# A change to a kernel

A Trainium2 kernel in raw Bass. Each change is traced through the code before it is run; then its result is given, and at the end why.

## The inputs

From the reference program:

~~~python
kernel_name = 'mk_decoder_postln_d1_seqx_r4_999e40'
~~~

The reference program's inputs, by name, type and shape:

~~~text
x: float32 [4, 512, 512]
itok_BxS_13_99985: int32 [4, 512]
ctx_2048: float32 [4, 512, 512]
L0_attn_Wi: float32 [512, 512]
L0_attn_Wf: float32 [512, 512]
L0_attn_Wg: float32 [512, 512]
L0_attn_Wo: float32 [512, 512]
L0_attn_g_norm_weight: float32 [512]
L0_ffn_factors: float32 [8, 512, 512]
L0_ffn_bias: float32 [512]
~~~

## The kernel

This version passes the check below. Parts that the changes do not touch are left out, as marked.

~~~python
from collections import namedtuple
from contextlib import ExitStack
import concourse.bass as bass
from concourse import mybir
ALU = mybir.AluOpType
ACT = mybir.ActivationFunctionType
F32, F32R, F16, BF16, I32 = (mybir.dt.float32, mybir.dt.float32r, mybir.dt.float16, mybir.dt.bfloat16,
                             mybir.dt.int32)
AX = mybir.AxisListType.X
P = 128
B, S, D = 4, 512, 512
KC = D // P
N_TILES = B * S // P
GT = 2
N_GROUPS = N_TILES // GT
GW = GT * P
PC = 2
N_EXPERTS = 4
# ... lines 19 to 27 left out
GUARD = 1e-5
QMAX = 127.0
MAGIC = 1.5 * 2.0 ** 23
HALF_BIAS = 1536.0
HALF_MAGIC = MAGIC + 0x6600
XS = 10
RING = 4
MERGE = 3
# ... lines 36 to 39 left out
def after(eng, sem, count):
    if count > 0:
        eng.wait_ge(sem, count)
# ... lines 43 to 51 left out
def decoder_layer(nc, x, tok, ctx_t, wf_t, wi_t, wg_t, wo_t, g_weight, factors, bias, ident_in, before_in,
# ... lines 53 to 57 left out
    W_F, W_I, W_G, W_O = range(4)
    with ExitStack() as whole:
        def sem(name):
            return whole.enter_context(nc.semaphore(name))
        def sb(name, shape, dt=F32, stack=whole):
            return stack.enter_context(nc.sbuf_tensor(name, shape, dt))
        bank_q, bank_a, bank_b, bank_c, bank_tr, bank_z, bank_y, bank_m = (
            whole.enter_context(nc.psum_tensor("bank_" + n, [P, D], F32)) for n in "q a b c tr z y m".split())
        halves_q = bank_q[:].bitcast(F16)
        with ExitStack() as as_loaded:
            c_stage = sb("c_stage", [P, N_EXPERTS * KC, D], F32, as_loaded)
            f_sum = sb("f_sum", [P, KC, D], F32, as_loaded)
        c_lo = sb("c_lo", [P, N_EXPERTS * KC, D], F32R)
# ... lines 71 to 78 left out
        minus_half = sb("minus_half", [P, GT])
        minus_one = sb("minus_one", [P, GT])
# ... lines 81 to 84 left out
        xq_t = sb("xq_t", [P, GT, KC, P], BF16)
# ... lines 86 to 90 left out
        sh_ch = sb("sh_ch", [P, 2, PC, GW])
        o_tok = sb("o_tok", [P, 2, GT, D])
        oq_t = sb("oq_t", [P, GT, KC, P], BF16)
# ... lines 94 to 103 stand in the diff
            sb(n, [P, 2, GT]) for n in ("n1_sum", "n1_mean", "n1_dev", "n1_v", "n1_d", "n1_b"))
        n2_sum, n2_mean, n2_dev, n2_v, n2_d, n2_b, n3_sum, n3_mean, n3_dev, n3_v, n3_d, n3_b = (
            sb(f"n{i}_{n}", [P, 2]) for i in (2, 3) for n in ("sum", "mean", "dev", "v", "d", "b"))
        with ExitStack() as early:
            w_stage = sb("w_stage", [P, 4, KC * D], F32, early)
            before = sb("before", [P, P], F32, early)
# ... lines 110 to 114 left out
            at_least = sb("at_least", [P, N_EXPERTS + 1, N_TILES], F32, early)
            chosen = sb("chosen", [P, N_EXPERTS, N_TILES], F32, early)
            in_tile = sb("in_tile", [P, 2, N_EXPERTS, N_TILES], F32, early)
            through = sb("through", [P, N_EXPERTS, N_TILES + 2], F32, early)
            filled = sb("filled", [P, N_EXPERTS, N_TILES + 2], F32, early)
            gain, order, number, slot_at, fills = (sb(n, [P, N_TILES + 1, N_EXPERTS], F32, early)
# ... lines 121 to 124 left out
            pos, over, shift, placed = (sb(n, [P, N_EXPERTS, N_TILES], F32, early)
                                        for n in ("pos", "over", "shift", "placed"))
            place_f = sb("place_f", [P, N_TILES], F32, early)
        c_hi = sb("c_hi", [P, N_EXPERTS * KC, D], F32R)
        a_hi, a_lo, h_hi, h_lo, m_hi, m_lo = (sb(n, [P, KC, P], F32R) for n in
# ... lines 130 to 135 left out
        s = by_name("""
            token_in before_in consts_in numbers_in ident_in gw bias factor0 w0 w1 w2 w3 ctx0 ctx1 ctx2 ctx3
# ... lines 138 to 146 stand in the diff
        s_ctx = (s.ctx0, s.ctx1, s.ctx2, s.ctx3)
        s_xg = (s.xg0, s.xg1, s.xg2, s.xg3, s.xg4, s.xg5, s.xg6, s.xg7)
# ... lines 149 to 155 stand in the diff
            return 0 <= g < N_GROUPS
        def is_slot_n(n):
            return 0 <= n < N_SLOTS
        with nc.Block() as block:
            @block.sync
            def _(sp):
                def load_weights(m):
                    sp.dma_start(w_stage[:, m, :].rearrange("p (k n) -> p k n", k=KC), chunked(w_t[m])
                                 ).then_inc(s_w[m], 16)
                def load_x(g):
                    after(sp, s.r, GT * (g - XS // GT) + GT)
                    at = GT * g % XS
                    sp.dma_start(xs[:, at:at + GT, :], x_tiles[:, GT * g:GT * g + GT, :]).then_inc(s_xg[g], 16)
                def load_ctx(e):
                    sp.dma_start(c_stage[:, KC * e:KC * (e + 1), :], chunked(ctx_t[e * D:(e + 1) * D, :])
                                 ).then_inc(s_ctx[e], 16)
# ... lines 172 to 179 left out
                load_x(0)
                load_weights(W_F)
                sp.dma_start(ident[:], ident_in).then_inc(s.ident_in, 16)
                sp.dma_start(consts[:], slot_in).then_inc(s.consts_in, 16)
# ... lines 184 to 203 stand in the diff
                for n in range(1, N_SLOTS):
                    load_rows(n)
            @block.gpsimd
            def _(pool):
                pool.memset(ones[:], 1.0).then_inc(s.ones, 1)
                pool.memset(at_least[:, 0, :], 1.0).then_inc(s.fixed, 1)
                pool.memset(at_least[:, N_EXPERTS, :], 0.0).then_inc(s.fixed, 1)
                pool.memset(through[:, :, 0], 0.0).then_inc(s.fixed, 1)
                pool.memset(minus_half[:], -0.5).then_inc(s.fixed, 1)
                pool.memset(minus_one[:], -1.0).then_inc(s.fixed, 1)
# ... lines 214 to 216 left out
                links = {}
                def link(ins, chain):
# ... lines 219 to 240 stand in the diff
                    link(pool.tensor_tensor(g_t2[:], g_t1[:], g_deq[:], ALU.mult), s.gch)
                    link(pool.tensor_scalar(g_ve[:], g_t2[:], 1.0 / D, EPS, ALU.mult, ALU.add), s.gch)
                    link(pool.tensor_tensor(g_r[:], g_ve[:], minus_half[:], ALU.pow), s.gch)
                    link(pool.tensor_tensor(g_f[:, i, :], g_deq[:], g_r[:], ALU.mult), s.gch)
                def scale_o(p):
                    i = p % 2
                    pool.wait_ge(s.sqo, GT * p + GT)
                    link(pool.tensor_tensor(o_t1[:], o_ss[:, i, :], g_f[:, i, :], ALU.mult), s.och)
                    link(pool.tensor_tensor(o_t2[:], o_t1[:], g_f[:, i, :], ALU.mult), s.och)
                    link(pool.tensor_scalar(o_ve[:], o_t2[:], 1.0 / D, EPS, ALU.mult, ALU.add), s.och)
                    link(pool.tensor_tensor(o_r[:], o_ve[:], minus_half[:], ALU.pow), s.och)
                    link(pool.tensor_tensor(o_fr[:], g_f[:, i, :], o_r[:], ALU.mult), s.och)
                    pool.wait_ge(s.mxo, GT * p + GT)
                    link(pool.tensor_tensor(o_mf[:], o_max[:, i, :], o_fr[:], ALU.mult), s.och)
# ... lines 255 to 264 stand in the diff
                def weight_ready(m):
                    pool.wait_ge(s.wclip, m + 1)
                    pool.tensor_scalar(w_q[:, m, KC // 2:, :].rearrange("p k n -> p (k n)"),
                                       w_stage[:, m, KC // 2 * D:], 1.0, -MAGIC, ALU.mult, ALU.add
                                       ).then_inc(s.wready_pool, 1)
                def low_of_ctx(chunks):
                    for c in chunks:
                        pool.wait_ge(s.hi, c + 1)
                        pool.tensor_tensor(c_lo[:, c, :], c_stage[:, c, :], c_hi[:, c, :].bitcast(F32),
                                           ALU.subtract).then_inc(s.split, 1)
                def add_factor(i):
                    if i == 1:
                        pool.wait_ge(s.factor0, 16)
                    else:
                        pool.wait_ge(s.facc, 16 * (i - 1))
                    pool.dma_start(f_sum[:], chunked(factors[i * D:(i + 1) * D, :]), accum_op=ALU.add
                                   ).then_inc(s.facc, 16)
# ... lines 282 to 299 left out
                def number_rows(p):
                    for j in range(GT):
                        after(pool, s_scat[j], 16 * p)
                        pool.tensor_copy(r1[:, j, D:ROW].bitcast(I32), numbers[:, GT * p + j:GT * p + j + 1]
                                         ).then_inc(s.number, 1)
                def scatter_rows(p):
                    for j in range(GT):
                        u = GT * p + j
                        pool.wait_ge(s.number, u + 1)
                        pool.wait_ge(s.x1, u + 1)
                        pool.indirect_dma_start(sorted_rows, bass.IndirectOffsetOnAxis(place[:, u:u + 1], 0), r1[:, j, :],
                                                None).then_inc(s_scat[j], 16)
                def token_of_row(n):
                    pool.wait_ge(s_rows[n % RING], 16 * (n // RING + 1))
                    pool.tensor_copy(token_of[:, n:n + 1], rows[:, n % RING, D:ROW].bitcast(I32)).then_inc(s.token, 1)
                def add_bias(n):
                    pool.wait_ge(s.tm, n + 1)
                    tile = x2[:, n % RING, :]
                    pool.tensor_tensor(tile, tile, bias_b[:], ALU.add).then_inc(s.x2b, 1)
# ... lines 319 to 324 left out
                def fill_events():
                    pool.wait_ge(s.through, N_EXPERTS)
# ... lines 327 to 344 left out
                def open_slots():
                    link(pool.tensor_scalar(slot_at[:], gain[:], -NO_SLOT, NO_SLOT, ALU.mult, ALU.add), s.route)
                    pool.tensor_tensor(slot_at[:], slot_at[:], number[:], ALU.add).then_inc(s.next_fill, 1)
                def places():
# ... lines 349 to 352 left out
                    link(pool.tensor_tensor(pos[:], pos[:], through[:, :, 0:N_TILES], ALU.add), s.route)
                    link(pool.tensor_tensor(pos[:], pos[:], in_tile[:, 0, :, :], ALU.add), s.route)
                    link(pool.tensor_scalar(over[:], pos[:], float(P), None, ALU.is_ge), s.route)
                    link(pool.tensor_tensor(shift[:], later, now, ALU.subtract), s.route)
                    link(pool.tensor_scalar(shift[:], shift[:], float(P), -float(P), ALU.mult, ALU.add), s.route)
                    link(pool.tensor_tensor(shift[:], shift[:], over[:], ALU.mult), s.route)
                    link(pool.tensor_scalar(placed[:], now, float(P), None, ALU.mult), s.route)
                    link(pool.tensor_tensor(placed[:], placed[:], pos[:], ALU.add), s.route)
                    link(pool.tensor_tensor(placed[:], placed[:], shift[:], ALU.add), s.route)
                    link(pool.tensor_tensor(placed[:], placed[:], chosen[:], ALU.mult), s.route)
                    link(pool.tensor_tensor(placed[:, 0:2, :], placed[:, 0:2, :], placed[:, 2:4, :], ALU.add), s.route)
# ... lines 364 to 416 stand in the diff
                        scale_g(g)
                    if n >= 2:
# ... lines 419 to 422 left out
                    number_rows(p)
                    if n >= 2:
                        power_3(n - 2)
                    token_of_row(n + 1)
                    power_1(p)
                    if n >= 2:
                        store(n - 2)
                    add_bias(n - 1)
# ... lines 431 to 437 stand in the diff
                        power_3(n - 3)
                    if is_slot_n(n - 2):
# ... lines 440 to 442 left out
                    if is_slot_n(n + 1):
                        token_of_row(n + 1)
# ... lines 445 to 449 left out
            def _(act):
                a = nc.scalar
                def square_x(g, j):
                    act.wait_ge(s_xg[g], 16)
                    after(act, s.xch, XCH * g)
                    a.activation(squares[:, 0, j, :], x_tile(g, j), ACT.Square, accum_out=x_ss[:, g % 2, j:j + 1]).then_inc(s.sqx, 1)
# ... lines 456 to 459 left out
                def weight_ready(m):
                    act.wait_ge(s.wclip, m + 1)
                    a.activation(flat(w_q[:, m, 0:KC // 2, :]), w_stage[:, m, 0:KC // 2 * D], ACT.Copy, bias=-MAGIC
                                 ).then_inc(s.wready, 1)
                def x_by_channel(g):
                    act.wait_ge(s.tx, g + 1)
                    after(act, s.zg, GT * g)
                    a.activation(xq_t[:].rearrange("p j k n -> p (j k n)"), halves_q, ACT.Copy, bias=-HALF_BIAS
                                 ).then_inc(s.xqt, 1)
                def max_row(g):
                    act.wait_ge(s.mcb, g + 1)
                    after(act, s.di, 2 * (g - 1))
                    a.activation(mc_row[:, g % 2, :], bank_c[:, 0:GW], ACT.Copy).then_inc(s.mce, 1)
                def tanh_f(g, c):
                    act.wait_ge(s.df, 2 * g + c + 1)
                    f = flat(t_ch[:, c, :, :])
                    a.activation(f, f, ACT.Tanh, scale=w_deq[:, W_F:W_F + 1]).then_inc(s.tanh, 1)
                def silu_i(g, c):
                    act.wait_ge(s.di, 2 * g + c + 1)
                    i = flat(i_ch[:, c, :, :])
                    a.activation(i, i, ACT.Silu, scale=w_deq[:, W_I:W_I + 1]).then_inc(s.silu, 1)
                def forget(g, c):
                    act.wait_ge(s.tanh, 2 * g + c + 1)
                    after(act, s.scan, 4 * (g - 1) + 2 * c + 2)
                    a.activation(flat(f_ch[:, c, :, :]), flat(t_ch[:, c, :, :]), ACT.Copy, bias=0.5, scale=0.5
                                 ).then_inc(s.fe, 1)
# ... lines 486 to 490 left out
                def silu_h(g, c):
                    act.wait_ge(s.scan, 4 * g + 2 * c + 2)
                    after(act, s.ts, GT * g)
                    a.activation(flat(sh_ch[:, c, :, :]), flat(h_ch[:, c, :, :]), ACT.Silu, scale=0.5
                                 ).then_inc(s.sh, 1)
                def square_o(p, j):
                    act.wait_ge(s.o, GT * p + j + 1)
                    after(act, s.o_a, p)
                    a.activation(squares[:, 2, j, :], o_tok[:, p % 2, j, :], ACT.Square, accum_out=o_ss[:, p % 2, j:j + 1]
                                 ).then_inc(s.sqo, 1)
# ... lines 501 to 518 left out
                def high_of_ctx(e, chunks):
                    act.wait_ge(s_ctx[e], 16)
                    act.wait_ge(s.wready, e + 1)
                    act.wait_ge(s.wready_pool, e + 1)
                    for c in chunks:
                        a.activation(c_hi[:, KC * e + c, :], c_stage[:, KC * e + c, :], ACT.Copy).then_inc(s.hi, 1)
                def high_of_factors():
                    act.wait_ge(s.facc, 16 * (RANK - 1))
                    for c in range(KC):
                        a.activation(f_hi[:, c, :], f_sum[:, c, :], ACT.Copy).then_inc(s.fhi, 1)
                def high(n, bank, dst, s_bank, s_free, s_done):
                    act.wait_ge(s_bank, n + 1)
                    after(act, s_free, n)
                    a.activation(flat(dst[:]), bank[:], ACT.Copy).then_inc(s_done, 1)
                def high_a(n):
                    high(n, bank_a if n > TAIL - 1 else bank_tr, a_hi, s.ta, s.z, s.tah)
# ... lines 535 to 538 left out
                def silu_z(n):
                    act.wait_ge(s.z, n + 1)
                    after(act, s.th, n)
                    a.activation(act_z[:], bank_z[:], ACT.Silu).then_inc(s.sz, 1)
# ... lines 543 to 566 left out
                square_x(0, 0)
                square_x(0, 1)
# ... lines 569 to 572 left out
                weight_ready(W_F)
                weight_sum(W_G)
                weight_ready(W_I)
# ... lines 576 to 634 stand in the diff
                    if is_group(g):
                        tanh_f(g, 0)
# ... lines 637 to 641 left out
                    high_a(n)
# ... lines 643 to 650 left out
                    if is_group(g):
                        silu_h(g, 0)
# ... lines 653 to 680 left out
                for n in range(TAIL, N_SLOTS + 3):
# ... lines 682 to 687 left out
                    if is_slot_n(n + 1):
                        high_a(n + 1)
# ... lines 690 to 698 left out
            def _(dve):
                v = nc.vector
                def max_x(g, j):
                    dve.wait_ge(s_xg[g], 16)
# ... lines 703 to 708 stand in the diff
                    for j in range(GT):
                        v.tensor_scalar(xq[:, j, :], x_tile(g, j), x_q[:, g % 2, j:j + 1], HALF_MAGIC, ALU.mult, ALU.add
                                        ).then_inc(s.qx, 1)
                def rescale(g, c, bank, dst, s_z, s_done):
                    dve.wait_ge(s_z, 2 * g + c + 1)
                    dve.wait_ge(s.mce, g + 1)
                    v.tensor_tensor(dst[:, c, :, :], bank[:].rearrange("p (a n) -> p a n", a=PC),
                                    mc_row[:, g % 2, None, :].to_broadcast([P, PC, GW]), ALU.mult).then_inc(s_done, 1)
                def rescale_f(g, c):
                    after(dve, s.fe, 2 * (g - 1) + c + 1)
                    rescale(g, c, (bank_c, bank_a)[c], t_ch, s.zf, s.df)
                def rescale_i(g, c):
                    after(dve, s.scan, 4 * (g - 1) + 2 * c + 2)
                    rescale(g, c, (bank_b, bank_c)[c], i_ch, s.zi, s.di)
                def gate_i(g, c):
                    dve.wait_ge(s.tanh, 2 * g + c + 1)
                    dve.wait_ge(s.silu, 2 * g + c + 1)
                    i = flat(i_ch[:, c, :, :])
                    v.scalar_tensor_tensor(i, flat(t_ch[:, c, :, :]), 1.0, i, ALU.subtract, ALU.mult).then_inc(s.ii, 1)
                def scans(g, c):
                    dve.wait_ge(s.fe, 2 * g + c + 1)
                    dve.wait_ge(s.ii, 2 * g + c + 1)
                    after(dve, s.sh, 2 * (g - 1) + c + 1)
                    after(dve, s.scan, 4 * (g - 1) + 2 * c + 2)
                    for i in range(PC):
                        v.tensor_tensor_scan(h_ch[:, c, i, :], f_ch[:, c, i, :], i_ch[:, c, i, :],
                                             0.0 if g % 2 == 0 else h_ch[:, c, i, GW - 1:GW], ALU.mult, ALU.subtract
                                             ).then_inc(s.scan, 1)
                def weigh_g(g, j):
                    dve.wait_ge(s.sqg, GT * g + j + 1)
                    after(dve, s.to, g - 1)
                    v.tensor_tensor(o_tok[:, g % 2, j, :], (bank_a, bank_b)[j][:], gw_b[:], ALU.mult).then_inc(s.gg, 1)
                def output(p, j):
# ... lines 742 to 744 left out
                    bank = (bank_z, bank_y)[j] if p < MERGE else (bank_a, bank_b)[j]
                    tile = o_tok[:, p % 2, j, :]
                    v.tensor_tensor(tile, tile, bank[:], ALU.mult).then_inc(s.o, 1)
# ... lines 748 to 752 left out
                def residual_1(p):
                    i = p % 2
                    dve.wait_ge(s.o_a, p + 1)
                    for j in range(GT):
# ... lines 757 to 759 left out
                        bank = (bank_m, bank_tr)[j] if p < MERGE else (bank_a, bank_b)[j]
# ... lines 761 to 765 left out
                def low_of_factors():
                    for c in range(KC):
                        dve.wait_ge(s.fhi, c + 1)
                        v.tensor_tensor(f_lo[:, c, :], f_sum[:, c, :], f_hi[:, c, :].bitcast(F32), ALU.subtract
                                        ).then_inc(s.fsplit, 1)
                def low(n, bank, hi, lo, s_hi, s_free, s_done):
                    dve.wait_ge(s_hi, n + 1)
                    after(dve, s_free, n)
                    v.tensor_tensor(flat(lo[:]), bank[:], flat(hi[:]).bitcast(F32), ALU.subtract).then_inc(s_done, 1)
# ... lines 775 to 780 left out
                def hidden(n):
                    dve.wait_ge(s.sz, n + 1)
                    v.tensor_tensor(act_z[:], bank_z[:], act_z[:], ALU.mult).then_inc(s.hid, 1)
                def residual_2(n):
# ... lines 785 to 787 left out
                    v.scalar_tensor_tensor(x2[:, n % RING, :], bank_y[:], 1.0, rows[:, n % RING, 0:D], ALU.mult, ALU.add,
# ... lines 789 to 792 left out
                def residual_3(n):
# ... lines 794 to 797 left out
                    v.scalar_tensor_tensor(r3[:, n % 2, :], bank_m[:], float(RANK) ** -0.5, x2[:, n % RING, :], ALU.mult,
                                           ALU.add, accum_out=n3_sum[:, i]).then_inc(s.r3, 1)
# ... lines 800 to 805 stand in the diff
                                    ALU.mult, ALU.max).then_inc(s.wmean, 1)
                    dve.wait_ge(s.wmean, m + 1)
                    v.reciprocal(w_scale[:, m:m + 1], w_mean[:, m:m + 1]).then_inc(s.wscale, 1)
                    v.tensor_scalar(w_deq[:, m:m + 1], w_mean[:, m:m + 1], (0.5 if m == W_F else 1.0) / QMAX, None,
                                    ALU.mult).then_inc(s.wscale, 1)
                    dve.wait_ge(s.wscale, 2 * m + 2)
                    v.tensor_scalar(w_stage[:, m, :], w_stage[:, m, :], w_scale[:, m:m + 1], 1.0, ALU.mult, ALU.min
                                    ).then_inc(s.wround, 1)
                    dve.wait_ge(s.wround, m + 1)
                    v.tensor_scalar(w_stage[:, m, :], w_stage[:, m, :], -1.0, MAGIC, ALU.max, ALU.add).then_inc(s.wclip, 1)
                def choose():
                    dve.wait_ge(s.token_in, 16)
                    for e in range(1, N_EXPERTS):
                        v.tensor_scalar(at_least[:, e, :], tokens[:], float(e * PER_EXPERT), None, ALU.is_ge
                                        ).then_inc(s.route_dve, 1)
                    dve.wait_ge(s.route_dve, N_EXPERTS - 1)
                    dve.wait_ge(s.fixed, 3)
                    v.tensor_tensor(chosen[:], at_least[:, 0:N_EXPERTS, :], at_least[:, 1:, :], ALU.subtract
                                    ).then_inc(s.chosen, 1)
                def count_tiles():
# ... lines 826 to 828 left out
                    dve.wait_ge(s.route_dve, N_EXPERTS)
                    for e in range(N_EXPERTS):
                        v.tensor_tensor_scan(through[:, e, 1:N_TILES + 1], ones[:, 0:N_TILES], in_tile[:, 1, e, :], 0.0,
                                             ALU.mult, ALU.add).then_inc(s.through, 1)
                def order_slots():
                    dve.wait_ge(s.gains, 1)
                    v.tensor_tensor_scan(order[:].rearrange("p t e -> p (t e)"), ones[:, 0:N_EVENTS],
                                         gain[:].rearrange("p t e -> p (t e)"), 0.0, ALU.mult, ALU.add).then_inc(s.orders, 1)
                def find_slots():
                    dve.wait_ge(s.numbers, 2)
                    v.tensor_reduce(event[:], diagonal[:], AX, ALU.add).then_inc(s.events, 1)
# ... lines 840 to 848 left out
                def slot_offsets():
                    dve.wait_ge(s.slot_mm, 1)
                    v.tensor_scalar(slot_off[:], bank_m[:, 0:N_SLOTS], float(KC), None, ALU.mult).then_inc(s.slot_off, 1)
                choose()
                max_x(0, 0)
                max_x(0, 1)
# ... lines 855 to 860 stand in the diff
                weight_scale(W_I)
# ... lines 862 to 867 stand in the diff
                rescale_i(0, 1)
# ... lines 869 to 874 stand in the diff
                scans(0, 1)
# ... lines 876 to 885 stand in the diff
                    rescale_f(g, 1)
                    output(p, 0)
                    output(p, 1)
                    rescale_i(g, 0)
# ... lines 890 to 906 stand in the diff
                    output(p, 0)
                    hidden(n - 1)
# ... lines 909 to 914 left out
                        rescale_i(g, 0)
                        rescale_i(g, 1)
# ... lines 917 to 926 stand in the diff
                        scans(g, 0)
                        gate_i(g, 1)
# ... lines 929 to 937 left out
                    if is_group(g + 2):
                        max_x(g + 2, 0)
                        max_x(g + 2, 1)
# ... lines 941 to 963 left out
            @block.tensor
            def _(pe):
                t = nc.tensor
                def weight_total(m):
                    pe.wait_ge(s.wabs, m + 1)
                    bank = (bank_z, bank_y, bank_tr, bank_z)[m]
                    if m == W_O:
                        pe.wait_ge(s.wmean, 1)
                    t.matmul(bank[:, 0:1], ones[:], w_sum[:, m:m + 1], start=True, stop=True).then_inc(s.wtot, 1)
                def ranks_in_tiles():
                    n = N_EXPERTS * N_TILES
                    pe.wait_ge(s.chosen, 1)
                    pe.wait_ge(s.before_in, 16)
# ... lines 977 to 980 left out
                def spread_slots():
                    pe.wait_ge(s.slot_sel, 1)
                    t.matmul(bank_m[:, 0:N_SLOTS], ones[:], is_slot[:], start=True, stop=True).then_inc(s.slot_mm, 1)
                def transpose_halves(src, s_src, count, s_done):
                    for j in range(GT):
                        pe.wait_ge(s_src, count - GT + 1 + j)
                        for c in range(KC):
# ... lines 988 to 990 left out
                def transpose_x(g):
                    transpose_halves(xq, s.qx, GT * g + GT, s.tx)
                def transpose_o(p):
                    transpose_halves(o_tok[:, p % 2, :, :], s.qo, GT * p + GT, s.to)
                def spread_max(g):
                    pe.wait_ge(s.x_mc, g + 1)
# ... lines 997 to 1000 left out
                    last.then_inc(s.mcb, 1)
                def by_channel(g, m, c, bank, s_done):
                    pe.wait_ge(s.xqt, g + 1)
# ... lines 1004 to 1012 left out
                def project_f(g):
                    pe.wait_ge(s.mce, g + 1)
# ... lines 1015 to 1019 left out
                def project_i(g):
# ... lines 1021 to 1023 left out
                    by_channel(g, W_I, 0, bank_b, s.zi)
                    pe.wait_ge(s.df, 2 * g + 1)
                    by_channel(g, W_I, 1, bank_c, s.zi)
                def project_g(g):
                    for j in range(GT):
                        pe.wait_ge((s.df, s.di)[j], 2 * g + 2 - j)
# ... lines 1030 to 1032 left out
                        for c in range(KC):
                            last = t.matmul((bank_a, bank_b)[j][:], xq_t[:, j, c, :], w_q[:, W_G, c, :], start=(c == 0),
                                            stop=(c == KC - 1))
                        last.then_inc(s.zg, 1)
                def silu_h_by_token(p):
                    pe.wait_ge(s.sh, 2 * p + 2)
                    for j in range(GT):
                        u = GT * p + j
# ... lines 1041 to 1046 stand in the diff
                            if p > MERGE:
                                pe.wait_ge(s.r, u - GT + 1)
                        for c in range(KC):
                            last = t.transpose(bank[:, c * P:(c + 1) * P], sh_ch[:, c // PC, c % PC, j * P:(j + 1) * P],
                                               ident[:])
                        last.then_inc(s.ts, 1)
                def project_back(p):
                    pe.wait_ge(s.oqt, p + 1)
                    for j in range(GT):
                        u = GT * p + j
                        if p < MERGE:
                            bank = (bank_m, bank_tr)[j]
                            after(pe, s.r, u - GT + 1)
                        else:
                            bank = (bank_a, bank_b)[j]
# ... lines 1062 to 1070 left out
                def transpose_a(n):
# ... lines 1072 to 1076 left out
                    else:
                        after(pe, s.thl, n)
                        if n == 0:
                            pe.wait_ge(s.r, GT * (MERGE - 1))
# ... lines 1081 to 1090 left out
                def product(n, bank, hi, lo, w_hi, w_lo, s_hi, s_lo, s_done):
                    pe.wait_ge(s_hi, n + 1)
                    for c in range(KC):
                        t.matmul(bank[:], hi[:, c, :], w_hi(c), start=(c == 0), stop=False)
                        t.matmul(bank[:], hi[:, c, :], w_lo(c), start=False, stop=False)
                    pe.wait_ge(s_lo, n + 1)
                    for c in range(KC):
                        last = t.matmul(bank[:], lo[:, c, :], w_hi(c), start=False, stop=(c == KC - 1))
                    last.then_inc(s_done, 1)
                def expert_product(n, bank, hi, lo, s_hi, s_lo, s_done):
                    at = pe.value_load(slot_off[0:1, n:n + 1], min_val=0, max_val=(N_EXPERTS - 1) * KC)
                    product(n, bank, hi, lo, lambda c: flat(c_hi[:, bass.ds(at + c, 1), :]),
                            lambda c: flat(c_lo[:, bass.ds(at + c, 1), :]), s_hi, s_lo, s_done)
# ... lines 1104 to 1110 stand in the diff
                def down(n):
                    after(pe, s.r2, n)
                    expert_product(n, bank_y, h_hi, h_lo, s.thh, s.thl, s.y)
                def mix(n):
                    after(pe, s.r3, n)
                    if n == 0:
                        pe.wait_ge(s.fsplit, KC)
# ... lines 1118 to 1126 left out
                project_i(0)
                project_g(0)
# ... lines 1129 to 1141 stand in the diff
                    project_g(g)
                    after(pe, s.oqt, p)
                    transpose_x(g + 1)
                    spread_max(g + 1)
                    if turn == MERGE:
                        transpose_a(0)
                    pe.wait_ge(s.xqt, g + 2)
                    transpose_o(p)
                    if turn == MERGE:
                        up(0)
                    if turn == 1:
                        pe.wait_ge(s.slot_off, 1)
                        pe.wait_ge(s.wready, W_O + 1)
                        pe.wait_ge(s.wready_pool, W_O + 1)
                    project_back(p)
                for turn in range(MERGE + 1, N_GROUPS + 1):
                    g, p, n = turn, turn - 1, 2 * turn - LEAD
# ... lines 1159 to 1164 left out
                    if n == 1:
                        pe.wait_ge(s.o, GT * MERGE)
# ... lines 1167 to 1177 left out
                    if n >= 2:
                        pe.wait_ge(s.xqt, min(g + 2, N_GROUPS))
                        transpose_m(n - 2)
                    up(n)
                    pe.wait_ge(s.xqt, min(g + 2, N_GROUPS))
# ... lines 1183 to 1240 left out
~~~

## The check

Each version is built for the chip and then run in the instruction-level simulator with its race detector on. The run must end, and the outputs must be finite and agree with the reference within bounds. A version can fail by a data race, a semaphore race, a deadlock, NaN or inf, wrong values, a read of memory that it has not written, or a refusal by the build. The simulator fills memory that was never written with NaN and refuses most reads of bytes that still belong to an earlier tile.

## Change 1, to the kernel above

~~~diff
--- before.py
+++ after.py
@@ -94,10 +94,10 @@
         r1 = sb("r1", [P, GT, ROW])
         squares = sb("squares", [P, 4, GT, D], BF16)
         w_sum, w_mean, w_scale, w_deq = (sb(n, [P, 4]) for n in ("w_sum", "w_mean", "w_scale", "w_deq"))
-        x_ss, x_max, x_mc, x_q, g_ss, g_f, o_ss, o_max, o_a = (
-            sb(n, [P, 2, GT]) for n in ("x_ss", "x_max", "x_mc", "x_q", "g_ss", "g_f", "o_ss", "o_max", "o_a"))
-        x_ve, x_r, x_mr, x_rc, x_r127, g_deq, g_t1, g_t2, g_ve, g_r = (
-            sb(n, [P, GT]) for n in ("x_ve", "x_r", "x_mr", "x_rc", "x_r127", "g_deq", "g_t1", "g_t2", "g_ve", "g_r"))
+        x_ss, x_max, x_r, x_mc, x_q, g_ss, g_f, o_ss, o_max, o_a = (
+            sb(n, [P, 2, GT]) for n in ("x_ss", "x_max", "x_r", "x_mc", "x_q", "g_ss", "g_f", "o_ss", "o_max", "o_a"))
+        x_ve, x_mr, x_rc, g_deq, g_t1, g_t2, g_ve, g_r = (
+            sb(n, [P, GT]) for n in ("x_ve", "x_mr", "x_rc", "g_deq", "g_t1", "g_t2", "g_ve", "g_r"))
         o_t1, o_t2, o_ve, o_r, o_fr, o_mf, o_mc, o_rc, o_rc127, o_q = (
             sb(n, [P, GT]) for n in ("o_t1", "o_t2", "o_ve", "o_r", "o_fr", "o_mf", "o_mc", "o_rc", "o_rc127", "o_q"))
         n1_sum, n1_mean, n1_dev, n1_v, n1_d, n1_b = (
@@ -138,9 +138,9 @@
             xg0 xg1 xg2 xg3 xg4 xg5 xg6 xg7 padded pad fixed ones ident_h warm
             wabs wtot wmean wscale wround wclip wready wready_pool
             chosen tiles next_fill through gains orders numbers events slot_sel slot_mm slot_off place route route_dve
-            sqx mxx xch xq_s x_mc qx tx xqt mcb mce zf zi df di tanh silu fe ii scan sh
+            sqx mxx xch x_mr x_mc x_rc xq_s qx tx xqt mcb mce zf zi df di tanh silu fe ii scan sh
             zg sqg gg gch g_f ts o mxo sqo och o_a oq_s qo to oqt wo r mean1 sq1 n1 b1 x1 number scat0 scat1
-            hi split facc fhi fsplit
+            hi split split_dve facc fhi fsplit
             rows0 rows1 rows2 rows3 ta tah tal z sz hid th thh thl y r2 mean2 sq2 n2 b2 x2 tm tmh tml x2b m
             r3 mean3 sq3 n3 b3 x3 token out0 out1""", lambda n: sem("s_" + n))
         s_w = (s.w0, s.w1, s.w2, s.w3)
@@ -149,7 +149,7 @@
         s_rows = (s.rows0, s.rows1, s.rows2, s.rows3)
         s_scat = (s.scat0, s.scat1)
         s_out = (s.out0, s.out1)
-        XCH, GCH = 5, 6
+        XCH, GCH = 2, 6
         def x_tile(g, j):
             return xs[:, (GT * g + j) % XS, :]
         def is_group(g):
@@ -184,20 +184,21 @@
                 load_weights(W_I)
                 load_weights(W_G)
                 load_x(1)
+                load_ctx(0)
+                load_x(2)
                 sp.dma_start(gw_b[:], g_weight.rearrange("(a n) -> a n", a=1).to_broadcast([P, D])).then_inc(s.gw, 16)
-                load_ctx(0)
                 load_ctx(1)
                 load_weights(W_O)
+                load_x(3)
                 load_ctx(2)
                 load_ctx(3)
-                load_x(2)
                 sp.dma_start(numbers[:], number_in).then_inc(s.numbers_in, 16)
                 sp.dma_start(f_sum[:], chunked(factors[0:D, :])).then_inc(s.factor0, 16)
                 sp.dma_start(bias_b[:], bias.rearrange("(a n) -> a n", a=1).to_broadcast([P, D])).then_inc(s.bias, 16)
                 sp.wait_ge(s.pad, 2)
                 sp.dma_start(sorted_rows[SURE * P:, :].rearrange("(k p) c -> p k c", p=P),
                              pad_row[:, None, :].to_broadcast([P, N_SLOTS - SURE, ROW])).then_inc(s.padded, 16)
-                for g in range(3, N_GROUPS - 1):
+                for g in range(4, N_GROUPS - 1):
                     load_x(g)
                 load_rows(0)
                 load_x(N_GROUPS - 1)
@@ -219,22 +220,15 @@
                     links[chain.name] = links.get(chain.name, 0) + 1
                     ins.then_inc(chain, 1)
                     pool.wait_ge(chain, links[chain.name])
-                def scale_x(g):
+                def power_x(g):
                     i = g % 2
                     pool.wait_ge(s.sqx, GT * g + GT)
+                    after(pool, s.xq_s, g - 1)
                     link(pool.tensor_scalar(x_ve[:], x_ss[:, i, :], 1.0 / D, EPS, ALU.mult, ALU.add), s.xch)
-                    link(pool.tensor_tensor(x_r[:], x_ve[:], minus_half[:], ALU.pow), s.xch)
-                    pool.wait_ge(s.mxx, GT * g + GT)
-                    link(pool.tensor_tensor(x_mr[:], x_max[:, i, :], x_r[:], ALU.mult), s.xch)
-                    after(pool, s.mcb, g - 1)
-                    pool.tensor_scalar(x_mc[:, i, :], x_mr[:], GUARD, None, ALU.max).then_inc(s.x_mc, 1)
-                    link(pool.tensor_scalar(x_r127[:], x_r[:], QMAX, None, ALU.mult), s.xch)
-                    pool.wait_ge(s.x_mc, g + 1)
-                    link(pool.tensor_tensor(x_rc[:], x_mc[:, i, :], minus_one[:], ALU.pow), s.xch)
-                    after(pool, s.qx, GT * (g - 1))
-                    pool.tensor_tensor(x_q[:, i, :], x_rc[:], x_r127[:], ALU.mult).then_inc(s.xq_s, 1)
+                    pool.tensor_tensor(x_r[:, i, :], x_ve[:], minus_half[:], ALU.pow).then_inc(s.xch, 1)
                 def scale_g(g):
                     i = g % 2
+                    pool.wait_ge(s.x_mc, g + 1)
                     link(pool.tensor_scalar(g_deq[:], x_mc[:, i, :], w_deq[:, W_G:W_G + 1], None, ALU.mult), s.gch)
                     pool.wait_ge(s.sqg, GT * g + GT)
                     link(pool.tensor_tensor(g_t1[:], g_ss[:, i, :], g_deq[:], ALU.mult), s.gch)
@@ -255,10 +249,12 @@
                     link(pool.tensor_scalar(o_mc[:], o_mf[:], GUARD, None, ALU.max), s.och)
                     link(pool.tensor_tensor(o_rc[:], o_mc[:], minus_one[:], ALU.pow), s.och)
                     link(pool.tensor_scalar(o_rc127[:], o_rc[:], QMAX, None, ALU.mult), s.och)
-                    link(pool.tensor_tensor(o_q[:], o_rc127[:], o_fr[:], ALU.mult), s.och)
+                    after(pool, s.qo, GT * p)
+                    pool.tensor_tensor(o_q[:], o_rc127[:], o_fr[:], ALU.mult).then_inc(s.oq_s, 1)
                     after(pool, s.r, GT * (p - 1))
                     pool.tensor_scalar(o_a[:, i, :], o_mc[:], w_deq[:, W_O:W_O + 1], None, ALU.mult).then_inc(s.o_a, 1)
                 def quantise_o(p):
+                    pool.wait_ge(s.oq_s, p + 1)
                     for j in range(GT):
                         tile = o_tok[:, p % 2, j, :]
                         pool.tensor_scalar(tile, tile, o_q[:, j:j + 1], HALF_MAGIC, ALU.mult, ALU.add).then_inc(s.qo, 1)
@@ -364,53 +360,56 @@
                     link(pool.tensor_tensor(place_f[:], placed[:, 0, :], placed[:, 1, :], ALU.add), s.route)
                     pool.tensor_copy(place[:], place_f[:]).then_inc(s.place, 1)
                 fill_events()
-                scale_x(0)
+                power_x(0)
                 number_slots()
                 weight_ready(W_F)
                 open_slots()
                 weight_ready(W_I)
-                scale_x(1)
+                power_x(1)
                 weight_ready(W_G)
                 places()
                 low_of_ctx(range(0, 2))
+                power_x(2)
                 scale_g(0)
                 low_of_ctx(range(2, 6))
                 weight_ready(W_O)
-                scale_x(2)
                 for turn in range(1, MERGE + 1):
                     g, p = turn, turn - 1
                     if p >= 1:
                         power_1(p - 1)
-                        scatter_rows(p - 1)
                     if turn == 1:
                         pool.wait_ge(s.padded, 16)
                         pool.wait_ge(s.numbers_in, 16)
                         pool.wait_ge(s.place, 1)
                         low_of_ctx(range(6, 8))
+                    if turn == MERGE:
+                        scatter_rows(p - 1)
                     scale_o(p)
-                    quantise_o(p)
-                    number_rows(p)
+                    if 1 <= p < MERGE - 1:
+                        scatter_rows(p - 1)
                     scale_g(g)
-                    scale_x(g + 2)
+                    power_x(g + 2)
                     if turn == 1:
                         add_factor(1)
+                        low_of_ctx(range(8, 9))
+                    if turn == 2:
                         add_factor(2)
-                        low_of_ctx(range(8, 12))
-                    if turn == 2:
-                        low_of_ctx(range(12, 16))
+                        low_of_ctx(range(9, 12))
+                    if turn == 3:
                         add_factor(3)
-                        add_factor(4)
-                    if turn == 3:
-                        add_factor(5)
-                        add_factor(6)
-                token_of_row(0)
-                add_factor(7)
+                        token_of_row(0)
+                    number_rows(p)
                 power_1(MERGE - 1)
+                add_factor(4)
                 scatter_rows(MERGE - 1)
                 for turn in range(MERGE + 1, N_GROUPS + 1):
                     g, p, n = turn, turn - 1, 2 * turn - LEAD
+                    if turn == MERGE + 2:
+                        add_factor(7)
                     scale_o(p)
                     quantise_o(p)
+                    if turn == MERGE + 1:
+                        add_factor(5)
                     power_2(n - 1)
                     token_of_row(n)
                     if is_group(g):
@@ -431,7 +430,9 @@
                     power_2(n)
                     scatter_rows(p)
                     if is_group(g + 2):
-                        scale_x(g + 2)
+                        power_x(g + 2)
+                    if turn == MERGE + 1:
+                        add_factor(6)
                 token_of_row(TAIL)
                 for n in range(TAIL, N_SLOTS + 3):
                     if is_slot_n(n - 3):
@@ -576,59 +577,63 @@
                 square_x(1, 0)
                 square_x(1, 1)
                 weight_ready(W_G)
+                high_of_ctx(0, range(2))
                 tanh_f(0, 0)
                 tanh_f(0, 1)
                 forget(0, 0)
                 silu_i(0, 0)
                 silu_i(0, 1)
+                square_x(2, 0)
+                square_x(2, 1)
                 forget(0, 1)
                 square_g(0, 0)
                 square_g(0, 1)
                 max_row(1)
                 x_by_channel(1)
+                silu_h(0, 0)
+                high_of_ctx(0, range(2, KC))
+                silu_h(0, 1)
                 weight_sum(W_O)
-                high_of_ctx(0, range(KC))
-                silu_h(0, 0)
-                silu_h(0, 1)
-                square_x(2, 0)
-                square_x(2, 1)
                 high_of_ctx(1, range(KC))
-                weight_ready(W_O)
                 for turn in range(1, MERGE + 1):
                     g, p = turn, turn - 1
                     if p >= 1:
                         square_1(p - 1)
                     tanh_f(g, 0)
                     tanh_f(g, 1)
+                    square_o(p, 0)
+                    square_o(p, 1)
                     if p >= 1:
                         norm_1(p - 1)
                     forget(g, 0)
-                    square_o(p, 0)
-                    square_o(p, 1)
                     silu_i(g, 0)
                     silu_i(g, 1)
                     forget(g, 1)
+                    if turn == 1:
+                        weight_ready(W_O)
                     square_g(g, 0)
                     square_g(g, 1)
                     max_row(g + 1)
                     x_by_channel(g + 1)
-                    if turn == MERGE:
-                        high_a(0)
                     square_x(g + 2, 0)
+                    square_x(g + 2, 1)
+                    silu_h(g, 0)
                     o_by_channel(p)
-                    silu_h(g, 0)
-                    square_x(g + 2, 1)
                     silu_h(g, 1)
                     if turn == 1:
                         high_of_ctx(2, range(KC))
+                    if turn == 2:
                         high_of_ctx(3, range(KC))
+                    if turn == MERGE:
+                        high_a(0)
                 square_1(MERGE - 1)
-                high_of_factors()
                 for turn in range(MERGE + 1, N_GROUPS + 1):
                     g, p, n = turn, turn - 1, 2 * turn - LEAD
                     silu_z(n - 1)
                     if turn == MERGE + 1:
                         norm_1(MERGE - 1)
+                    if turn == MERGE + 2:
+                        high_of_factors()
                     square_o(p, 0)
                     square_o(p, 1)
                     high_h(n - 1)
@@ -703,6 +708,25 @@
                     after(dve, s.xq_s, g - 1)
                     v.tensor_reduce(x_max[:, g % 2, j:j + 1], x_tile(g, j), AX, ALU.max, apply_absolute_value=True
                                     ).then_inc(s.mxx, 1)
+                def scale_x(g):
+                    i = g % 2
+                    dve.wait_ge(s.xch, XCH * (g + 1))
+                    dve.wait_ge(s.mxx, GT * g + GT)
+                    v.tensor_tensor(x_mr[:], x_max[:, i, :], x_r[:, i, :], ALU.mult).then_inc(s.x_mr, 1)
+                    dve.wait_ge(s.x_mr, g + 1)
+                    after(dve, s.mcb, g - 1)
+                    after(dve, s.gch, GCH * (g - 1))
+                    v.tensor_scalar(x_mc[:, i, :], x_mr[:], GUARD, None, ALU.max).then_inc(s.x_mc, 1)
+                    dve.wait_ge(s.x_mc, g + 1)
+                    v.reciprocal(x_rc[:], x_mc[:, i, :]).then_inc(s.x_rc, 1)
+                    dve.wait_ge(s.x_rc, g + 1)
+                    v.scalar_tensor_tensor(x_q[:, i, :], x_rc[:], QMAX, x_r[:, i, :], ALU.mult, ALU.mult).then_inc(s.xq_s, 1)
+                def quantise_o(p):
+                    dve.wait_ge(s.oq_s, p + 1)
+                    dve.wait_ge(s.sqo, GT * p + GT)
+                    for j in range(GT):
+                        tile = o_tok[:, p % 2, j, :]
+                        v.tensor_scalar(tile, tile, o_q[:, j:j + 1], HALF_MAGIC, ALU.mult, ALU.add).then_inc(s.qo, 1)
                 def quantise_x(g):
                     dve.wait_ge(s.xq_s, g + 1)
                     after(dve, s.tx, g)
@@ -800,6 +824,11 @@
                     dve.wait_ge(s.r3, n + 1)
                     after(dve, s.b3, n - 1)
                     v.tensor_scalar(n3_mean[:, i], n3_sum[:, i], -1.0 / D, None, ALU.mult).then_inc(s.mean3, 1)
+                def low_of_ctx(chunks):
+                    for c in chunks:
+                        dve.wait_ge(s.hi, c + 1)
+                        v.tensor_tensor(c_lo[:, c, :], c_stage[:, c, :], c_hi[:, c, :].bitcast(F32), ALU.subtract
+                                        ).then_inc(s.split_dve, 1)
                 def weight_scale(m):
                     dve.wait_ge(s.wtot, m + 1)
                     v.tensor_scalar(w_mean[:, m:m + 1], (bank_z, bank_y, bank_tr, bank_z)[m][:, 0:1], 1.0 / (D * D), GUARD,
@@ -855,6 +884,7 @@
                 count_tiles()
                 dve.wait_ge(s.ident_in, 16)
                 v.tensor_copy(ident_h[:], ident[:]).then_inc(s.ident_h, 1)
+                scale_x(0)
                 weight_scale(W_F)
                 quantise_x(0)
                 order_slots()
@@ -862,6 +892,7 @@
                 max_x(1, 0)
                 max_x(1, 1)
                 weight_scale(W_G)
+                scale_x(1)
                 rescale_f(0, 0)
                 rescale_f(0, 1)
                 rescale_i(0, 0)
@@ -869,6 +900,8 @@
                 quantise_x(1)
                 find_slots()
                 next_fills()
+                max_x(2, 0)
+                max_x(2, 1)
                 gate_i(0, 0)
                 scans(0, 0)
                 gate_i(0, 1)
@@ -876,10 +909,7 @@
                 dve.wait_ge(s.gw, 16)
                 weigh_g(0, 0)
                 weigh_g(0, 1)
-                weight_scale(W_O)
                 slot_offsets()
-                max_x(2, 0)
-                max_x(2, 1)
                 for turn in range(1, MERGE + 1):
                     g, p = turn, turn - 1
                     rescale_f(g, 0)
@@ -890,17 +920,23 @@
                     rescale_i(g, 1)
                     max_o(p, 0)
                     max_o(p, 1)
+                    if turn == 1:
+                        weight_scale(W_O)
+                    scale_x(g + 1)
                     quantise_x(g + 1)
                     gate_i(g, 0)
                     scans(g, 0)
                     gate_i(g, 1)
+                    quantise_o(p)
                     scans(g, 1)
                     weigh_g(g, 0)
                     weigh_g(g, 1)
+                    max_x(g + 2, 0)
+                    max_x(g + 2, 1)
+                    if turn == 2:
+                        low_of_ctx(range(3 * KC, 4 * KC))
                     if turn == MERGE:
                         low_a(0)
-                    max_x(g + 2, 0)
-                    max_x(g + 2, 1)
                     residual_1(p)
                 for turn in range(MERGE + 1, N_GROUPS + 1):
                     g, p, n = turn, turn - 1, 2 * turn - LEAD
@@ -917,10 +953,11 @@
                     max_o(p, 0)
                     max_o(p, 1)
                     if is_group(g + 1):
+                        scale_x(g + 1)
                         quantise_x(g + 1)
                     residual_2(n - 1)
                     low_a(n)
-                    if turn == MERGE + 1:
+                    if turn == MERGE + 2:
                         low_of_factors()
                     if is_group(g):
                         gate_i(g, 0)
@@ -1041,6 +1078,8 @@
                         if p < MERGE:
                             bank = (bank_z, bank_y)[j]
                             after(pe, s.o, u - GT + 1)
+                            if p == 0 and j == 0:
+                                pe.wait_ge(s.wmean, 4)
                         else:
                             bank = (bank_a, bank_b)[j]
                             pe.wait_ge(s.gg, u + 1)
@@ -1104,7 +1143,8 @@
                 def up(n):
                     after(pe, s.hid, n)
                     if n == 0:
-                        pe.wait_ge(s.split, N_EXPERTS * KC)
+                        pe.wait_ge(s.split, 3 * KC)
+                        pe.wait_ge(s.split_dve, KC)
                         pe.wait_ge(s.slot_off, 1)
                         pe.wait_ge(s.o, GT * (MERGE - 1) + 1)
                     expert_product(n, bank_z, a_hi, a_lo, s.tah, s.tal, s.z)
@@ -1129,13 +1169,10 @@
                 pe.wait_ge(s.xqt, 1)
                 transpose_x(1)
                 spread_max(1)
+                spread_slots()
                 weight_total(W_O)
-                pe.wait_ge(s.through, N_EXPERTS)
-                spread_slots()
                 for turn in range(1, MERGE + 1):
                     g, p = turn, turn - 1
-                    if turn == 1:
-                        pe.wait_ge(s.wmean, 4)
                     project_f(g)
                     silu_h_by_token(p)
                     project_i(g)
~~~

### Trace

1. The diff, hunk by hunk.
- Buffers: `x_r` becomes `[P, 2, GT]` and `x_r127` goes.
- Semaphores: `x_mr`, `x_rc` and `split_dve` are added. `XCH` goes from 5 to 2.
- Sync: loads of x groups 2 and 3 move earlier among the ctx loads.
- Pool `scale_x` is reduced to `power_x`. `scale_g` gains a wait on `x_mc`.
- `scale_o` counts its `o_q` write on `oq_s`, and pool `quantise_o` waits on it.
- Pool schedule: `quantise_o` is dropped from turns 1..3; scatters, factors and ctx lows are re-placed.
- Act schedule: `high_of_ctx`, `square_x`, `square_o`, `weight_ready(W_O)` and `high_of_factors` are moved.
- DVE: new `scale_x`, `quantise_o` and `low_of_ctx`. `weight_scale(W_O)` moves from before the turns into turn 1; `max_x(2)` moves.
- PE `silu_h_by_token`: new `pe.wait_ge(s.wmean, 4)` for p = 0, j = 0.
- PE `up`: waits on `split` 12 and `split_dve` 4.
- PE prologue: `spread_slots()` comes before `weight_total(W_O)`, the wait on `through` goes, and so does the turn 1 `wmean` wait ahead of `project_f`.

2. `power_x(g)` has one link plus `.then_inc(s.xch, 1)`, so 2 per group, which is `XCH`. The `pow` reads `x_ve` after its link. `x_r[:, i]` is rewritten only after `after(pool, s.xq_s, g - 1)`; for g = 2 that is `xq_s` >= 1, the last reader of slot 0.
`scale_x(g)` waits on `xch` 2(g+1) and `mxx` 2g+2. Each DVE-to-DVE read has its own wait: `x_mr`, `x_mc`, `x_rc`. This matters, since the Trainium skill states in its vector engine page that the DRAIN does not make a same-engine read-after-write safe.
Overwriting `x_mc[:, i]` waits on `mcb` g-1 and on `gch` 6(g-1). `scale_g` has six links (g_deq, g_t1, g_t2, g_ve, g_r, g_f), so for g = 2 the value 6 is `scale_g(0)` finished. The two operands of each new DVE instruction are SBUF tiles starting at partition 0, so they are legal.

3. Does removing `o_q` from the `och` chain lose an order? Pool `quantise_o` waits on `oq_s` p+1, and the next `o_q` write waits on `qo` 2p. DVE `quantise_o(p)` waits on `oq_s` and `sqo`. For p = 3 the pool's own increments of `qo` follow `after(pool, s.qo, 6)`, so DVE's six increments precede them. Two engines feed `qo`, but never unordered with each other.

4. Are the ctx chunks all covered? Pool takes 0..1, 2..5, 6..7, 8, 9..11, twelve in all, matching `split` 3*KC = 12. DVE takes 12..15, matching `split_dve` 4. Factors run 1, 2, 3, 4, 5, 6, then 7 at the start of turn 5. `high_of_factors` and `low_of_factors` sit in turn 5, after its issue. No count is missing.

5. Scatters: turn 2 does `scatter_rows(0)`, turn 3 does `scatter_rows(1)`, and after the loop comes `scatter_rows(2)`. `number_rows(p)` waits on 16p and always follows `scatter_rows(p-1)`. For turn 2 that is 16 after scatter 0, which is satisfiable.

6. PE prologue. `spread_slots` writes `bank_m` after `slot_sel` 1. DVE's slot work precedes it: `find_slots()` and `next_fills()` stand after `quantise_x(1)`, with no printed dependence on `weight_total(W_O)`. The lines that increment `slot_sel` are left out. The counting scans precede that slot work in DVE program order.

7. The moved weight scale. The increments of `wmean` come from `weight_scale(m)`, which itself does `dve.wait_ge(s.wmean, m + 1)`, so there is one per weight. Before the turns DVE runs W_F, W_I and W_G, giving `wmean` = 3. The fourth increment now belongs to `if turn == 1: weight_scale(W_O)`.
Its place in DVE's stream for turn 1 (g = 1, p = 0) is: `rescale_f(1, 0)`, `rescale_f(1, 1)`, `output(0, 0)`, `output(0, 1)`, `rescale_i(1, 0)`, `rescale_i(1, 1)`, `max_o(0, 0)`, `max_o(0, 1)`, then `weight_scale(W_O)`.

8. What does `output(0, 0)` need? It computes `v.tensor_tensor(tile, tile, bank[:], ALU.mult)` with `bank = (bank_z, bank_y)[j]` for p < MERGE. Those bytes are the transposes of `sh_ch` that PE writes in `silu_h_by_token(0)`, whose last one does `last.then_inc(s.ts, 1)`. The three lines before the bank line are left out, so the wait itself is unseen. The data flow demands `ts` >= 1: nothing else in the printed flow tells DVE that `bank_z` holds the transposed values.

9. Where is PE then? Turn 1 runs `project_f(1)` and then `silu_h_by_token(0)`. `project_f(1)` needs `mce` 2, which Act gives in its prologue through `max_row(1)`. For j = 0, u = 0, `after(pe, s.o, -1)` is empty, and then `pe.wait_ge(s.wmean, 4)` holds the queue before the first `t.transpose`. `ts` therefore stays 0.

10. Could anything else lift `wmean` to 4? Pool and Act show no increment, and PE's `weight_total` increments `wtot`. `weight_total(W_O)` has run, so `wtot` is 4, but that only enables `weight_scale(W_O)`, which DVE has not reached. Engine queues do not skip: DVE is strict FIFO.
The loop is closed. PE waits for `wmean` 4 from DVE, DVE stands at `output(0, 0)` waiting for `ts` 1 from PE, and the increment lies behind that instruction.

11. Did the old order avoid this? There `weight_scale(W_O)` stood before the turn loop, so the fourth `wmean` came with no need of `ts`. The wait is meant to keep `bank_z[:, 0:1]`, the weight total, from being overwritten by the transposes. With the reader now behind a consumer of those transposes, the protection and the order contradict each other.

12. Do other engines stop first? Pool's `weight_ready(W_O)`, ahead of the turns, waits on `wclip` 4, which also comes from the unreached `weight_scale(W_O)`. Act's turn 1 reaches `square_o(0, 0)` and waits on `o` 1. Both hang as followers. Nothing in steps 2 to 6 gives a race or wrong value before this point.

13. Forecast: the cycle PE `wmean` 4 -> DVE `output(0, 0)` -> `ts` 1 -> PE arises in turn 1 on every schedule. The one unseen link is the wait in `output`, whose presence the passing data flow requires. The run should stop in a deadlock.

Verdict before the run: it deadlocks (chance of passing: 3 in 100).

### Result

The version failed with a data race.

~~~text
RaceCondition: Single-core race (core 0)
READ(x_ve) without proper synchronization with prior op WRITE(x_ve) which is Pool instruction #29, but this READ is only synchronized with Pool instructions through #26.
Prior Instruction I-210 :  PL TensorScalarPtr wait:S[s_sqx]>=4 out=[dt.float32@x_ve_set:[[2, 128], [1, 2]]] in=[dt.float32@x_ss_set+2:[[4, 128], [1, 2]], 0.001953125, 0.00001] op0=AluOpType.mult reverse0=False op1=AluOpType.add reverse1=False apply_transpose=False is_tensor_scalar_addr=False is_scalar_tensor_tensor=False is_tensor_tensor_scan=False negate_second_output=False  update:S[s_xch]++1
Current Instruction I-212 :  PL TensorTensor wait:S[s_xch]>=2 out=[dt.float32@x_r_set+2:[[4, 128], [1, 2]]] in=[dt.float32@x_ve_set:[[2, 128], [1, 2]], dt.float32@minus_half_set:[[2, 128], [1, 2]]] op=AluOpType.pow  update:S[s_xch]++1
~~~

## Trying a fix

The read of `x_ve` by the `pow` in `power_x(1)` (I-212) waits for `s_xch` >= 2, while I-210, its writer with `s_sqx` >= 4, makes the third increment. `link` waits on `links[chain.name]`, but the changed `pow` increments `s.xch` outside `link`. After group 0 the semaphore is 2 and the dictionary 1; group 1 then waits for 2, already reached, instead of 3. The `pow` must be counted by `link`, which keeps two increments per group for `XCH`. No other printed chain mixes both forms across calls. Steps 7 to 10 also show a cycle: `silu_h_by_token(0)` needs `wmean` 4, but `weight_scale(W_O)` stands behind `output(0, 0)`, which likely waits on `ts`. It belongs before the outputs, still in turn 1.

~~~diff
--- before.py
+++ after.py
@@ -226,5 +226,5 @@
                     after(pool, s.xq_s, g - 1)
                     link(pool.tensor_scalar(x_ve[:], x_ss[:, i, :], 1.0 / D, EPS, ALU.mult, ALU.add), s.xch)
-                    pool.tensor_tensor(x_r[:, i, :], x_ve[:], minus_half[:], ALU.pow).then_inc(s.xch, 1)
+                    link(pool.tensor_tensor(x_r[:, i, :], x_ve[:], minus_half[:], ALU.pow), s.xch)
                 def scale_g(g):
                     i = g % 2
@@ -915,4 +915,6 @@
                     rescale_f(g, 0)
                     rescale_f(g, 1)
+                    if turn == 1:
+                        weight_scale(W_O)
                     output(p, 0)
                     output(p, 1)
@@ -921,6 +923,4 @@
                     max_o(p, 0)
                     max_o(p, 1)
-                    if turn == 1:
-                        weight_scale(W_O)
                     scale_x(g + 1)
                     quantise_x(g + 1)
~~~

Every `xch` increment now passes through `link`, so group 1 waits for 3 and then 4, while `XCH` stays 2. `weight_scale(W_O)` needs only `wtot` 4, which PE gives before turn 1, and `project_f(1)` feeds the `rescale_f` calls ahead of it without `wmean` 4. The cycle is therefore open. The remaining risk is in left-out waits around the moved factor, scatter and context work, which the early race could have hidden; a pass is more likely than not. Chance of passing: 72 in 100.

The patched version passed the check.

The run confirms that both hunks together pass; it was not made on a chip. The `link` hunk cures the race. Neither hunk ran alone, and the cycle rests on the left-out lines of `output`, so the move of `weight_scale(W_O)` is unproven. `wtot` 4 is the only count that `weight_scale(W_O)` awaits from another engine; its waits for `wmean`, `wscale` and `wround` are on counts that DVE raises itself. Given up are Pool running on past the `pow`, and the total's place behind the outputs. By the printed lines its old place before `slot_offsets()` should serve too, but that was not run.

## Why change 1 failed

The rule that a Pool read after a Pool write needs a wait or an explicit drain that covers the write is the checker's, from the message. A wait that a helper writes from its own count gives that order only while every increment of the semaphore is counted. The old `scale_x` put all five `xch` increments through `link`, which protected `x_ve`.

The Trainium skill's GPSIMD page puts the stale read where a different core wrote the partitions. Both operands here start at partition 0, so each core reads its own. Likely only the checker objects, so the `link` hunk likely satisfies the check without changing a value on a chip.

The trace in hindsight. Step 2 went wrong: "The `pow` reads `x_ve` after its link." It checked that `XCH` equals two increments per group, but assumed that the link's wait covers the write just issued. `links` was never run for g = 1, though the body of `link` and the bare `.then_inc(s.xch, 1)` are both printed.

The deadlock of steps 7 to 11 follows from the printed lines, given the unseen `ts` wait, but no run showed it: the race lies in `power_x(1)`, in Pool's prologue, and was reported first. Step 13 therefore named the wrong failure. Step 12 is false where it says that nothing in steps 2 to 6 gives a race before that point: the `x_ve` race of step 2 does. The patched version has no such cycle, since `weight_scale(W_O)` stands before `output(0, 0)`. It passed with both hunks in, so it does not prove that the cycle was real.

To carry over. When an instruction is taken out of a helper that counts increments at build time but still raises the same semaphore, run the helper's count beside the real value into the second group, where the awaited number first falls behind if the bare increment is the last of its group, as here.
